# A change to a kernel

A Trainium2 kernel in Tile for eight cores. Each change is traced through the code before it is run; then its result is given, and at the end why.

## The inputs

From the reference program:

~~~python
kernel_name = 'mk_hybrid_d1_jaxref_r8_85cd35'
~~~

The reference program's inputs, by name, type and shape, before any split over the cores:

~~~text
L0_attn_a_x: bfloat16 [2, 2048, 128]
L0_attn_a_Wqkv: bfloat16 [384, 128]
L0_attn_a_Wproj: bfloat16 [128, 128]
L0_attn_a_bproj: bfloat16 [128]
L0_attn_b_W_pe: bfloat16 [8, 62]
L0_attn_b_b_pe: bfloat16 [62]
L0_attn_b_stt_energy: bfloat16 [1, 16, 1, 31]
L0_attn_b_W_fc: bfloat16 [128, 128]
L0_attn_b_gamma: bfloat16 [128]
L0_attn_b_beta: bfloat16 [128]
L0_ffn_ln_gamma: bfloat16 [128]
L0_ffn_ln_beta: bfloat16 [128]
L0_ffn_router_w: bfloat16 [8, 128]
L0_ffn_w12: bfloat16 [8, 1024, 128]
L0_ffn_w3: bfloat16 [8, 128, 512]
~~~

## The kernel

This version passes the check below. Parts that the changes do not touch are left out, as marked.

~~~python
from contextlib import ExitStack, contextmanager
import concourse.bass as bass
from concourse import mybir
from concourse.libnrt import PhysicalAddress, get_dma_mask_from_physical
from concourse.masks import make_identity
from concourse.replica_groups import logical_to_physical_core_id
BF = mybir.dt.bfloat16
F32 = mybir.dt.float32
I32 = mybir.dt.int32
U32 = mybir.dt.uint32
AF = mybir.ActivationFunctionType
ALU = mybir.AluOpType
AX = mybir.AxisListType
ET = mybir.EngineType
ALL = [list(range(8))]
NT = 4
CAP = 1280.0
def input_shard_spec():
    return {
        "L0_attn_a_x": ("core_a", ("core_b", "hbm"), None),
        "L0_ffn_w12": (None, ("core_a", "core_b", "hbm"), None),
        "L0_ffn_w3": (None, ("core_a", "core_b", "hbm"), None),
    }
def kernel(tc, ins, outs):
    nc = tc.nc
    ins = {k: v[:] for k, v in ins.items()}
    V, S, G, T = nc.vector, nc.scalar, nc.gpsimd, nc.tensor
    def flat(ap):
        return ap.rearrange("p a b -> p (a b)")
    @contextmanager
    def after(*engines):
        with ExitStack() as st:
            for e in engines:
                prev = next((i for i in reversed(nc.cur_bb.bb.instructions) if i.engine == e), None)
                if prev is not None:
                    st.enter_context(tc.issue_after(prev))
            yield
    @contextmanager
    def ordered(*engines):
        bb = nc.cur_bb
        last = bb.bb.instructions[-1]
        yield
        assert nc.cur_bb is bb
        traced = bb.bb.instructions
        start = next(k for k in reversed(range(len(traced))) if traced[k] is last) + 1
        prev = {}
        for i in traced[start:]:
            if i.engine in engines:
                if i.engine in prev:
                    tc.add_manual_dep(i, prev[i.engine].name, mybir.DependencyInfo(mybir.DependencyClass.NoSync, mybir.DependencyReason.DATA), reason="ordered")
                prev[i.engine] = i
    def spin(n, ps):
        for _ in range(n):
            T.matmul(ps, ident[:], mask8[:].rearrange("p a b -> p (a b)").unsqueeze(1).broadcast_to([128, 2, 128]), start=True, stop=True, skip_group_check=True)
    def warm(n, bank):
        jk = banks[bank].tile([128, 2, 128], F32, name="jk", tag="bank")
        spin((n + 1) // 2, jk[:])
    STRICT = (ET.PE, ET.DVE, ET.Activation)
# ... lines 59 to 63 left out
    ):
        banks = [psum.enter_context(tc.psum_pool(name=f"bank{i}", bufs=1, reuse_waits="tile")) for i in range(8)]
        class Rot:
            def __init__(self, *idx):
                self.idx, self.k = idx, 0
            def tile(self, shape, dtype, name, tag=None):
                p = banks[self.idx[self.k % len(self.idx)]]
                self.k += 1
                return p.tile(shape, dtype, name=name, tag="bank")
        xb = cp.tile([128, NT, 128], BF, name="xb")
        nc.sync.dma_start(out=xb[:].rearrange("p (a b) c -> p a (b c)", b=2), in_=ins["L0_attn_a_x"].rearrange("o (a p b) c -> p (o a) (b c)", p=128, b=2))
        wq_raw = cp.tile([128, 3, 128], BF, name="wq_raw")
        nc.scalar.dma_start(out=wq_raw[:], in_=ins["L0_attn_a_Wqkv"].rearrange("(j e) c -> e j c", e=128))
        w12_raw = cp.tile([128, 8, 128], BF, name="w12_raw")
        nc.sync.dma_start(out=w12_raw[:], in_=ins["L0_ffn_w12"].rearrange("e f d -> f e d"))
        w3_raw = cp.tile([128, 512], BF, name="w3_raw")
        nc.scalar.dma_start(out=w3_raw[:], in_=ins["L0_ffn_w3"].rearrange("e d f -> (e d) f"))
        wp_raw = cp.tile([128, 128], BF, name="wp_raw")
        nc.sync.dma_start(out=wp_raw[:], in_=ins["L0_attn_a_Wproj"])
        bproj_row = cp.tile([1, 128], BF, name="bproj_row")
        nc.sync.dma_start(out=bproj_row[:], in_=ins["L0_attn_a_bproj"].unsqueeze(0))
        ident = cp.tile([128, 128], BF, name="ident")
        make_identity(nc, ident[:])
        eps = cp.tile([128, 3], F32, name="eps")
        for i, v in enumerate((1e-5, 1e-10, 1e-6)):
            V.memset(eps[:, i : i + 1], v)
        nident = cp.tile([128, 128], BF, name="nident")
        ones = cp.tile([128, 128], BF, name="ones")
        V.memset(ones[:], 1.0)
        maskh = cp.tile([128, 16], BF, name="maskh")
# ... lines 94 to 96 left out
        mask8 = cp.tile([128, 16, 8], BF, name="mask8")
        G.tensor_copy(mask8[:], maskh[:].unsqueeze(2).broadcast_to([128, 16, 8]))
        pid = G.partition_id()
        i8 = cp.tile([128, 8], I32, name="i8")
        G.iota(i8[:], pattern=[[1, 8]], base=0, channel_multiplier=0)
        r8 = cp.tile([128, 8], F32, name="r8")
        G.tensor_copy(r8[:], i8[:])
        i84 = cp.tile([128, 2, 4], I32, name="i84")
        G.iota(i84[:], pattern=[[0, 2], [1, 4]], base=0, channel_multiplier=0)
        q8 = cp.tile([128, 8], F32, name="q8")
        G.tensor_copy(q8[:], flat(i84[:]))
        pidf = cp.tile([128, 1], F32, name="pidf")
        G.tensor_copy(pidf[:], r8[:, bass.ds(pid, 1)])
        qf = cp.tile([128, 1], F32, name="qf")
        G.tensor_copy(qf[:], q8[:, bass.ds(pid, 1)])
        b4f = cp.tile([128, 1], F32, name="b4f")
        G.tensor_tensor(b4f[:], pidf[:], qf[:], ALU.subtract)
        b4e = cp.tile([128, 1], F32, name="b4e")
        G.tensor_scalar(b4e[:], b4f[:], 4.0, None, ALU.add)
        ge4 = cp.tile([128, 8], F32, name="ge4")
        G.tensor_scalar(ge4[:], r8[:], b4f[:], None, ALU.is_ge)
        sel_bt = cp.tile([128, 8], F32, name="sel_bt")
        G.tensor_scalar(sel_bt[:], r8[:], b4e[:], None, ALU.is_lt)
        G.tensor_tensor(sel_bt[:], sel_bt[:], ge4[:], ALU.mult)
        def stat_tiles(nm):
            return (
                op.tile([128, NT, 6], F32, name=nm + "st"),
                op.tile([128, NT, 2], F32, name=nm + "mv"),
                op.tile([128, NT], F32, name=nm + "rs"),
            )
        def stat(s, xt, n):
            V.bn_stats(s[0][:, n, :], xt[:, n, :])
            V.bn_aggr(s[1][:, n, :], s[0][:, n, :])
        def rstd(s, mul, which, a=0, b=NT):
            S.activation(s[2][:, a:b], s[1][:, a:b, 1], AF.Abs_reciprocal_sqrt, bias=eps[:, which : which + 1], scale=mul)
        def preload(func, after):
            d = wp.tile([128, 1], F32, name="dummy")
            S.activation(d[:], after, func)
        def norm(out, xt, s, n, eng=None):
            (eng or V).tensor_scalar(out, xt, s[1][:, n, 0:1], s[2][:, n : n + 1], ALU.subtract, ALU.mult)
        def late_consts(c):
            tri2 = c["tri2"] = cp.tile([128, 2, 256], BF, name="tri2")
            for b in range(2):
                G.affine_select(out=tri2[:, b, :].rearrange("p (u v) -> p u v", u=2), in_=ones[:].unsqueeze(1).broadcast_to([128, 2, 128]), pattern=[[128, 2], [1, 128]], compare_op=ALU.is_ge, fill=0.0, base=-b, channel_multiplier=-2)
            pm1f = cp.tile([128, 1], F32, name="pm1f")
            G.tensor_scalar(pm1f[:], pidf[:], -1.0, None, ALU.add)
            selp = c["selp"] = cp.tile([128, 2, 8], F32, name="selp")
            G.tensor_tensor(selp[:, 0], sel_lt[:], ge4[:], ALU.mult)
# ... lines 145 to 147 left out
            base_s = cp.tile([128, 1], F32, name="base_s")
            G.tensor_scalar(base_s[:], qf[:], 512.0, None, ALU.mult)
            iu = cp.tile([128, 5], I32, name="iu")
            G.iota(iu[:], pattern=[[128, 5]], base=-29, channel_multiplier=1)
            cntf = cp.tile([128, 5], F32, name="cntf")
            G.tensor_scalar(cntf[:], iu[:], base_s[:], None, ALU.add)
            posm = cp.tile([128, 1], F32, name="posm")
            G.tensor_scalar(posm[:], cntf[:, 0:1], 0.5, None, ALU.is_gt)
            G.tensor_scalar(cntf[:, 0:1], cntf[:, 0:1], 1.0, None, ALU.max)
            c["cntf"], c["posm"] = cntf, posm
            c["invc"] = cp.tile([128, 640], F32, name="invc")
            wblk = c["wblk"] = cp.tile([128, 62, 16], BF, name="wblk")
            G.tensor_tensor(wblk[:], wpe_rep[:].unsqueeze(2).broadcast_to([128, 62, 16]), maskh[:].unsqueeze(1).broadcast_to([128, 62, 16]), ALU.mult)
            bpeh = cp.tile([1, 62], BF, name="bpeh")
            G.tensor_copy(bpeh[:, 31:62], bpe_row[:, 31:62])
            G.tensor_scalar(bpeh[:, 0:31], bpe_row[:, 0:31], 0.5, None, ALU.mult)
            c["brow"] = cp.tile([128, 62, 16], BF, name="brow")
            c["bpeh"] = bpeh
            c["sttk"] = cp.tile([128, 31, 16], BF, name="sttk")
            CW = c["CW"] = cp.tile([128, 16, 8, 2, 9], BF, name="CW")
            cwo = c["cwo"] = cp.tile([128, 128], BF, name="cwo")
            G.memset(cwo[:], 1.0)
            band = c["band"] = cp.tile([128, 192], BF, name="band")
            bnd = cp.tile([64, 192], BF, name="bnd")
# ... lines 172 to 175 left out
            c["we"] = [cp.tile([128, 8, 64], BF, name=f"we{n}") for n in range(NT)]
            for n in range(NT):
                G.memset(c["we"][n][:, :, 62:64], 0.0)
            c["oall"] = op.tile([128, 8, 2, 256], BF, name="oall")
            c["cid"] = cp.tile([128, 544, 2], BF, name="cid")
            G.memset(c["cid"][:, 542:544, :], 0.0)
        def late_pieces(c):
            rcn = cp.tile([128, 5], F32, name="rcn")
            dg = c["dg"] = cp.tile([128, 5, 128], F32, name="dg")
            def counts():
                V.reciprocal(rcn[:], c["cntf"][:])
                V.tensor_tensor(rcn[:, 0:1], rcn[:, 0:1], c["posm"][:], ALU.mult)
            def diag(*js):
                def f():
                    for j in js:
                        G.tensor_scalar(dg[:, j, :], identf[:], rcn[:, j : j + 1], None, ALU.mult)
                return f
            def one(i):
                return lambda: G.tensor_scalar(c["CW"][:, :, :, i, 8:9].rearrange("p a b c -> p (a b) c"), c["cwo"][:].unsqueeze(2), par[:, i : i + 1], None, ALU.mult)
            def brow():
                G.tensor_scalar(nident[:], ident[:], -1.0, None, ALU.mult)
                G.memset(c["brow"][:], 0.0)
                G.tensor_copy(c["brow"][0:1], c["bpeh"][:].unsqueeze(2).broadcast_to([1, 62, 16]))
            def sttk():
                G.tensor_copy(c["sttk"][:], stt_hk[:].rearrange("p h k -> p k h"))
            return {11: brow, 12: sttk, 13: counts, 15: diag(0), 17: diag(1), 18: diag(2), 20: diag(3), 22: diag(4), 26: one(0), 28: one(1)}
        rep8 = cp.tile([8, 16, 8], BF, name="rep8")
        G.tensor_copy(rep8[:], ident[0:8, 0:8].unsqueeze(1).broadcast_to([8, 16, 8]))
        wf_raw = cp.tile([128, 128], BF, name="wf_raw")
        rt_raw = cp.tile([8, 128], BF, name="rt_raw")
        lngb_b = cp.tile([128, 2], BF, name="lngb_b")
        wpe8 = cp.tile([8, 62], BF, name="wpe8")
        bpe_row = cp.tile([1, 62], BF, name="bpe_row")
        stt_hk = cp.tile([128, 16, 31], BF, name="stt_hk")
        gb_bc = cp.tile([128, 2, 128], BF, name="gb_bc")
# ... lines 211 to 220 left out
        W12 = cp.tile([128, 8, 8, 128], BF, name="W12")
        W3 = cp.tile([128, 8, 4, 128], BF, name="W3")
        kve = op.tile([128, 8, 9], F32, name="kve")
        x1 = op.tile([128, NT, 128], F32, name="x1")
        s1 = stat_tiles("m1")
        C = {}
        identf = cp.tile([128, 128], F32, name="identf")
        lngb = cp.tile([128, 2], F32, name="lngb")
        ebase = cp.tile([128, 4], F32, name="ebase")
        onesf = cp.tile([128, 128], F32, name="onesf")
        tri_s = cp.tile([128, 128], BF, name="tri_s")
        tri = cp.tile([128, 128], BF, name="tri")
        sel_lt = cp.tile([128, 8], F32, name="sel_lt")
        wpe_rep = cp.tile([128, 62], BF, name="wpe_rep")
        wfcT = cp.tile([128, 128], BF, name="wfcT")
        rtT = cp.tile([128, 8], BF, name="rtT")
        par = cp.tile([128, 2], F32, name="par")
        alt = cp.tile([1, 2, 128], BF, name="alt")
        def pool_consts():
            make_identity(nc, identf[:])
            G.tensor_copy(lngb[:], lngb_b[:])
            G.memset(onesf[:], 1.0)
            G.memset(ebase[:], 2.718281828459045)
            G.affine_select(out=tri[:], in_=ones[:], pattern=[[1, 128]], compare_op=ALU.is_ge, fill=0.0, base=0, channel_multiplier=-1)
            G.affine_select(out=tri_s[:], in_=ones[:], pattern=[[1, 128]], compare_op=ALU.is_ge, fill=0.0, base=-1, channel_multiplier=-1)
            G.tensor_scalar(sel_lt[:], r8[:], pidf[:], None, ALU.is_lt)
        pp0, pp1, pj0, pj1, pt_ = Rot(0, 1), Rot(3, 4), Rot(2), Rot(5), Rot(6, 7)
        if True:
            wqT = cp.tile([128, 3, 128], BF, name="wqT")
            xn = op.tile([128, NT, 128], BF, name="xn")
            xnT = op.tile([128, 512], BF, name="xnT")
            phik = op.tile([128, NT, 128], BF, name="phik")
            vx = op.tile([128, NT, 129], BF, name="vx")
            phiq = op.tile([128, 512], BF, name="phiq")
            w12m = cp.tile([128, 8, 128], BF, name="w12m")
            w3m = cp.tile([128, 4, 128], BF, name="w3m")
            wprojT = cp.tile([128, 128], BF, name="wprojT")
            kvm = op.tile([128, 16, 8], F32, name="kvm")
            kvs = op.tile([128, 9], F32, name="kvs")
            sa = stat_tiles("a")
            def phi_act(ps):
                e = wp.tile([128, 512], BF, name="phie", bufs=3)[:, 0 : ps.shape[1]]
                S.activation(e, ps, AF.Exp)
                return e
            def phi_dve(out, ps, e):
                V.tensor_scalar(e, e, 1.0, None, ALU.min)
                V.scalar_tensor_tensor(out, ps, 0.0, e, ALU.max, ALU.add)
            with ordered(*STRICT):
                preload(AF.Abs_reciprocal_sqrt, eps[:, 0:1])
                pt = pt_.tile([128, 1024], BF, name="pt", tag="t")
# ... lines 271 to 280 left out
                ptx = [pt_.tile([128, 1024], BF, name=f"ptx{i}", tag="t") for i in range(2)]
# ... lines 282 to 286 left out
                kps = [p_.tile([128, 2, 128], F32, name=f"kps{i}", tag="p") for i, p_ in enumerate((pp0, pp1))]
                for n in range(NT):
                    T.matmul(kps[n // 2][:, n % 2, :], xnT[:, 128 * n : 128 * n + 128], wqT[:, 1, :], start=True, stop=True)
                vps = pp0.tile([128, 512], F32, name="vps", tag="p")
# ... lines 291 to 296 left out
                pt12 = pt_.tile([128, 1024], BF, name="pt12", tag="t")
# ... lines 298 to 300 left out
                qps = pp1.tile([128, 512], F32, name="qps", tag="p")
                T.matmul(qps[:], wqT[:, 0, :], xnT[:], start=True, stop=True)
                kvps = pp0.tile([128, 129], F32, name="kvps", tag="p")
# ... lines 304 to 306 left out
                V.tensor_copy(kvs[:, 8:9], kvps[:, 128:129])
                V.tensor_reduce(kvs[:, 0:8], kvm[:].rearrange("p h m -> p m h"), AX.X, ALU.add)
                eq = phi_act(qps[:])
                phi_dve(phiq[:], qps[:], eq)
                pt3 = pt_.tile([128, 1024], BF, name="pt3", tag="t")
# ... lines 312 to 317 left out
                prj = [p_.tile([128, 2, 128], F32, name=f"prj{i}", tag="prj") for i, p_ in enumerate((pj0, pj1))]
# ... lines 319 to 322 left out
                ptw = pt_.tile([128, 1024], BF, name="ptw", tag="t")
# ... lines 324 to 328 left out
                wrp = pp1.tile([128, 64], F32, name="wrp", tag="p")
# ... lines 330 to 339 left out
                def send12(i):
                    cc.remote_dma_broadcast_einops(W12[:, :, 2 * i : 2 * i + 2, :], w12m[:, 2 * i : 2 * i + 2, :], remote_sem=s[i], repeat="R p e f -> S p R e f")
# ... lines 342 to 353 left out
            with ordered(*STRICT):
                kvt = op.tile([128, 8, 9], F32, name="kvt")
                V.tensor_tensor(kvt[:], kve[:], sel_bt[:].unsqueeze(2).broadcast_to([128, 8, 9]), ALU.mult)
                kvsum = op.tile([128, 9], F32, name="kvsum")
                V.tensor_reduce(kvsum[:], kvt[:].rearrange("p r f -> p f r"), AX.X, ALU.add)
                KS = op.tile([128, 128], BF, name="KS")
                V.tensor_scalar(KS[:], flat(mask8[:]), kvsum[:, 8:9], None, ALU.mult)
                warm(14, 6)
                KV = op.tile([128, 16, 8], BF, name="KV")
                V.tensor_tensor(KV[:], kvsum[:, 0:8].unsqueeze(1).broadcast_to([128, 16, 8]), mask8[:], ALU.mult)
                attT = op.tile([128, 512], BF, name="attT")
                dn, oo = [], []
                for i in range(2):
                    d_ = (pp0, pp1)[i].tile([128, 256], F32, name=f"dn{i}", tag="p")
                    T.matmul(d_[:], KS[:], phiq[:, 256 * i : 256 * i + 256], start=True, stop=True)
                    dn.append(d_)
                for i in range(2):
                    o_ = (pp0, pp1)[i].tile([128, 256], F32, name=f"oo{i}", tag="p")
                    T.matmul(o_[:], flat(KV[:]), phiq[:, 256 * i : 256 * i + 256], start=True, stop=True)
                    oo.append(o_)
                warm(18, 6)
                for i in range(2):
                    cs_ = slice(256 * i, 256 * i + 256)
                    dq = wp.tile([128, 256], F32, name="dq")
# ... lines 378 to 391 left out
                xh1 = op.tile([128, NT, 128], F32, name="xh")
                def x1_copy(i):
                    S.copy(x1[:, 2 * i : 2 * i + 2, :], prj[i][:])
                for n in range(NT):
                    norm(xh1[:, n, :], prj[n // 2][:, n % 2, :], s1, n)
        def moe(xh, nm, xin, done, hook=None, first=None, act_half=1, split=False, ahead=2):
            pg, pu, pm = Rot(0, 1, 2), Rot(3, 4, 5), Rot(6, 7)
            items = [(e, c, None) for e in range(7) for c in range(4)]
            items += [(7, (0, 1), 0), (7, (2, 3), 0), (7, (0, 1), 1), (7, (2,), 1), (7, (3,), 1)] if split else [(7, c, None) for c in range(4)]
            N = len(items)
            at = [0.0]
            for it in items:
                at.append(at[-1] + (1.0 if it[2] is None else 0.5 * len(it[1])))
            cols = lambda a: slice(0, 512) if a is None else slice(256 * a, 256 * a + 256)
            tiles = lambda a: range(NT) if a is None else range(2 * a, 2 * a + 2)
            with ordered(*STRICT):
                ptf = [pm.tile([128, 256], F32, name=f"ptf{i}", tag="m") for i in range(2)]
                xT = op.tile([128, 512], BF, name="xT")
                xTb = op.tile([128, 512], F32, name="xTb")
                xlo = op.tile([128, 512], BF, name="xlo")
# ... lines 412 to 415 left out
                def early_mm(ks, half=slice(0, 256)):
                    for k in ks:
                        early[k] = (pg.tile([128, 512], F32, name="g", tag="g"), pu.tile([128, 512], F32, name="u", tag="u"))
                        if not act_half and k == 0:
                            spin(3, early[k][0][:, 256:512].rearrange("p (a b) -> p a b", a=2))
                        for j in range(2):
                            T.matmul(early[k][j][:, half], W12[:, 4 * j + k, 0, :], xT[:, half], start=True, stop=True)
                for i in range(2):
                    half = slice(256 * i, 256 * i + 256)
                    for n in () if act_half else tiles(i):
                        T.transpose(ptf[i][:, 128 * (n % 2) : 128 * (n % 2) + 128], xh[:, n, :], identf[:])
                    if i == 1:
                        S.activation(xT[:, half], ptf[i][:], AF.Identity, bias=lngb[:, 1:2], scale=lngb[:, 0:1])
                    else:
                        V.tensor_scalar(xT[:, half], ptf[i][:], lngb[:, 0:1], lngb[:, 1:2], ALU.mult, ALU.add)
                    if i == 0 and act_half:
                        early_mm(range(ahead))
                    elif i and not act_half:
                        early_mm(range(ahead))
                if first is not None:
                    for i in range(2):
                        first(i)
                for i in range(2):
                    G.tensor_scalar(xTb[:, 256 * i : 256 * i + 256], xT[:, 256 * i : 256 * i + 256], lngb[:, 1:2], None, ALU.subtract)
                hs, ys, finished = {}, {}, []
                gate = op.tile([128, NT, 8], F32, name="gate")
                acc = op.tile([128, NT, 128], F32, name=nm + "acc")
                def ffn1(k):
                    e, c, a = items[k]
                    if a is not None:
                        w = 256 * len(c)
                        g = pg.tile([128, 512], F32, name="g", tag="g")[:, 0:w]
                        u = pu.tile([128, 512], F32, name="u", tag="u")[:, 0:w]
                        for o, b in ((g, 0), (u, 4)):
                            for i, ci in enumerate(c):
                                T.matmul(o[:, 256 * i : 256 * i + 256], W12[:, b + ci, e, :], xT[:, cols(a)], start=True, stop=True)
                        sg = wp.tile([128, 512], BF, name="sg", bufs=4)[:, 0:w]
                        S.activation(sg, g, AF.Silu)
                        hs[k] = sg, u
                        return
                    t = cols(a)
                    w = t.stop - t.start
                    g0, u0 = early.pop(k, (None, None))
                    v = slice(256, 512) if g0 else slice(0, w)
                    t = slice(256, 512) if g0 else t
                    g = (g0 or pg.tile([128, 512], F32, name="g", tag="g"))[:, 0:w]
                    T.matmul(g[:, v], W12[:, c, e, :], xT[:, t], start=True, stop=True)
                    sg = wp.tile([128, 512], BF, name="sg", bufs=4)[:, 0:w]
                    S.activation(sg, g, AF.Silu)
                    u = (u0 or pu.tile([128, 512], F32, name="u", tag="u"))[:, 0:w]
                    T.matmul(u[:, v], W12[:, 4 + c, e, :], xT[:, t], start=True, stop=True)
                    if k == 31 and not split:
                        ub = wp.tile([128, 256], BF, name="ub")
                        S.copy(ub[:], u[:, 256:512])
                        u = u, ub
                    if k in (1, 3, 5, 7):
                        ub = wp.tile([128, 512], BF, name="ub")
                        S.copy(ub[:], u)
                        u = ub[:]
                    hs[k] = sg, u
                def hmul(k):
                    sg, u = hs[k]
                    h = wp.tile([128, 512], BF, name="h", bufs=9)[:, 0 : sg.shape[1]]
                    if k == 31 and not split:
                        V.tensor_tensor(h[:, 0:256], sg[:, 0:256], u[0][:, 0:256], ALU.mult)
                        h1 = wp.tile([128, 256], BF, name="h1", bufs=1)
                        G.tensor_tensor(h1[:], sg[:, 256:512], u[1][:], ALU.mult)
                        hs[k] = h, h1
                        return
                    V.tensor_tensor(h, sg, u, ALU.mult)
                    hs[k] = h
                def ffn2(k):
                    e, c, a = items[k]
                    if a == 1 and c[0] == 0:
                        ys[e] = pu.tile([128, NT, 128], F32, name="yl", tag="u")
                    elif e not in ys:
                        ys[e] = pm.tile([128, NT, 128], F32, name="y", tag="m")
                    y = ys[e]
                    if k == 31 and not split:
                        return
                    h = hs.pop(k)
                    cc_ = (c,) if a is None else c
                    for j, ci in enumerate(cc_):
                        for i, n in enumerate(tiles(a)):
                            T.matmul(y[:, n, :], h[:, 256 * j + 128 * i : 256 * j + 128 * i + 128], W3[:, :, ci, 16 * e : 16 * e + 16], start=(ci == 0 and i == 0), stop=(ci == 3), skip_group_check=True)
                    if cc_[-1] == 3:
                        finished.append((e, a))
                yws = {}
                def evacuate(e, i):
                    y = ys[e]
                    if i == 0 or e not in yws:
                        yws[e] = wp.tile([128, NT, 128], F32, name="yw", bufs=3)
                    for n in (2 * i, 2 * i + 1):
                        S.activation(yws[e][:, n, :], y[:, n, :], AF.Copy, scale=gate[:, n, e : e + 1])
                    if e >= 5:
                        half = slice(2 * i, 2 * i + 2)
                        G.tensor_tensor(acc[:, half, :], yws[e][:, half, :], acc[:, half, :], ALU.add)
                    elif i == 1:
                        G.tensor_tensor(acc[:], yws[e][:], (xin if e == 0 else acc)[:], ALU.add)
                lg = pm.tile([128, NT, 8], F32, name="lg", tag="m")
                cps = pm.tile([128, NT + 1, 8], F32, name="cps", tag="m")
                lgs = op.tile([128, NT, 8], F32, name="lgs")
                srt = op.tile([128, NT, 8], F32, name="srt")
                sri = op.tile([128, NT, 8], U32, name="sri")
                idx = op.tile([128, NT, 2], F32, name="idx")
                oh = op.tile([128, 2, NT, 8], F32, name="oh")
                mask = op.tile([128, NT, 8], BF, name="mask")
                posl = op.tile([128, NT + 1, 8], F32, name="posl")
                cev = op.tile([128, 8, 8], F32, name=nm + "cev")
                d2 = op.tile([128, NT], F32, name="d2")
                sm = op.tile([128, NT], F32, name="sm")
                p12 = op.tile([128, 2, NT], F32, name="p12")
                gw = op.tile([128, 2, NT, 8], F32, name="gw")
                cm = op.tile([128, 8, 8], F32, name="cm")
                pre = op.tile([128, 8], F32, name="pre")
                kept = op.tile([128, NT, 8], F32, name="kept")
                def r_low(i):
                    if True:
                        V.scalar_tensor_tensor(xlo[:, 256 * i : 256 * i + 256], ptf[i][:], lngb[:, 0:1], xTb[:, 256 * i : 256 * i + 256], ALU.mult, ALU.subtract)
                def r_logits(i):
                    for n in (2 * i, 2 * i + 1):
                        T.matmul(lg[:, n, :], xT[:, 128 * n : 128 * n + 128], rtT[:], start=True, stop=False)
                        T.matmul(lg[:, n, :], xlo[:, 128 * n : 128 * n + 128], rtT[:], start=False, stop=True)
                def r_max():
                    V.tensor_scalar(lgs[:], lg[:], -1e4, 1e4, ALU.max, ALU.min)
                    for n in range(NT):
                        V.max(srt[:, n, :], lgs[:, n, :])
                def r_index():
                    for n in range(NT):
                        V.max_index(sri[:, n, :], srt[:, n, :], lgs[:, n, :])
                    G.tensor_copy(idx[:], sri[:, :, 0:2])
                def r_onehot():
                    V.tensor_tensor(
                        oh[:].rearrange("p k n e -> p n k e"),
                        r8[:].unsqueeze(1).unsqueeze(1).broadcast_to([128, NT, 2, 8]),
                        idx[:].unsqueeze(3).broadcast_to([128, NT, 2, 8]),
                        ALU.is_equal,
                    )
                    G.tensor_tensor(mask[:], oh[:, 0], oh[:, 1], ALU.add)
                def r_count():
                    with after(ET.Pool):
                        G.tensor_tensor(d2[:], srt[:, :, 1], srt[:, :, 0], ALU.subtract)
                        G.tensor_tensor(d2[:], ebase[:], d2[:], ALU.pow)
                        G.tensor_scalar(sm[:], d2[:], 1.0, 1e-12, ALU.add, ALU.add)
                    for n in range(NT):
                        T.matmul(cps[:, NT, :], ones[:], mask[:, n, :], start=(n == 0), stop=(n == NT - 1))
                    for n in range(NT):
                        a, b = divmod(n, 2)
                        for m in range(2 * a):
                            T.matmul(cps[:, n, :], ones[:], mask[:, m, :], start=(m == 0), stop=False)
                        T.matmul(cps[:, n, :], (tri if b else tri_s)[:], mask[:, 2 * a, :], start=(a == 0), stop=False)
                        T.matmul(cps[:, n, :], tri_s[:], mask[:, 2 * a + 1, :], start=False, stop=True)
                def r_exchange():
                    V.tensor_copy(posl[:], cps[:])
                    with tc.collective(replica_groups=ALL, shared_outs=[cev[:]], sems=1) as cc:
                        (rsem,) = cc.sems
                        cc.remote_dma_broadcast_einops(cev[:], posl[:, NT, :], remote_sem=rsem, repeat="R p f -> S p R f")
                        cc.wait_inc(rsem, 16, acquire=[cev[:]])
                def r_gate():
                    V.reciprocal(p12[:, 0], sm[:])
                    G.tensor_tensor(p12[:, 1], d2[:], p12[:, 0], ALU.mult)
                    G.tensor_tensor(gw[:], oh[:], p12[:].unsqueeze(3).broadcast_to([128, 2, NT, 8]), ALU.mult)
                    G.tensor_tensor(gate[:], gw[:, 0], gw[:, 1], ALU.add)
                def r_prefix():
                    G.tensor_tensor(cm[:], cev[:], sel_lt[:].unsqueeze(2).broadcast_to([128, 8, 8]), ALU.mult)
                    V.tensor_reduce(pre[:], cm[:].rearrange("p r e -> p e r"), AX.X, ALU.add)
                    V.tensor_scalar(pre[:], pre[:], -1.0, CAP - 0.5, ALU.mult, ALU.add)
                def r_kept():
                    V.tensor_tensor(kept[:], posl[:, 0:NT, :], pre[:].unsqueeze(1).broadcast_to([128, NT, 8]), ALU.is_lt)
                    G.tensor_tensor(gate[:], gate[:], kept[:], ALU.mult)
                steps = {1: [lambda: r_low(0)], 2: [lambda: r_logits(0), lambda: r_low(1)], 3: [lambda: r_logits(1), r_max], 4: [r_index], 5: [r_onehot], 6: [r_count], 7: [r_exchange], 8: [r_gate], 9: [r_prefix], 10: [r_kept]}
                todo, k2, freed = [], 0, {-2: 0, -1: 0}
                for j in range(N + 4):
                    k = at[min(j, N)] + 0.5 * max(0, j - N) * (2 - split)
                    if j < N:
                        ffn1(j)
                    for f in steps.get(j, []):
                        f()
                    if 1 <= j <= N:
                        hmul(j - 1)
                    if j >= 11:
                        for e, a in [f for f in finished]:
                            if e < 6:
                                todo += [(e, 0), (e, 1)]
                            elif e == 6 and split:
                                todo.append((6, 0))
                            elif e == 6 and j >= 32:
                                for n in (0, 1):
                                    V.scalar_tensor_tensor(acc[:, n, :], ys[6][:, n, :], gate[:, n, 6:7], acc[:, n, :], ALU.mult, ALU.add)
                                evacuate(6, 1)
                            elif e == 7:
                                assert not todo or split
                                done(a, ys[7], acc, gate)
                            else:
                                continue
                            finished.remove((e, a))
                        if split and j == N:
                            for n in (2, 3):
                                V.scalar_tensor_tensor(acc[:, n, :], ys[6][:, n, :], gate[:, n, 6:7], acc[:, n, :], ALU.mult, ALU.add)
                        for _ in range(2 if j < 13 else 1):
                            if todo:
                                e, i = todo.pop(0)
                                evacuate(e, i)
                                if i == 1:
                                    freed[e] = k + 2
                    n2 = 0
                    lag = (3 if k < 28 else 1) if split else (3 if k < 28 else 4)
                    while k2 < min(N, j) and at[k2] <= k - lag and (items[k2][0] in ys or freed.get(items[k2][0] - 2, 99) <= k) and (n2 < 2 or k > 29):
                        ffn2(k2)
                        k2 += 1
                        n2 += 1
                    if hook and j in hook:
                        with after(ET.Pool, ET.SP):
                            hook[j]()
                assert k2 == N, k2
                def last(a):
                    for b in range(2):
                        T.matmul(ys[7][:, 2 * a + b, :], hs[31][a][:, 128 * b : 128 * b + 128], W3[:, :, 3, 112:128], start=False, stop=True, skip_group_check=True)
                if not split:
                    done(ys[7], acc, gate, last)
                else:
                    for e, a in finished:
                        assert e == 7
                        done(a, ys[7], acc, gate)
        x2 = op.tile([128, NT, 128], F32, name="x2")
        sb = stat_tiles("b")
        def done1(y, acc, gate, last):
            last(0)
            last(1)
            preload(AF.Abs_reciprocal_sqrt, eps[:, 0:1])
            def add(n):
                V.scalar_tensor_tensor(x2[:, n, :], y[:, n, :], gate[:, n, 7:8], acc[:, n, :], ALU.mult, ALU.add)
            def bn(n):
                V.bn_stats(sb[0][:, n, :], x2[:, n, :])
            def ag(n):
                V.bn_aggr(sb[1][:, n, :], sb[0][:, n, :])
            for f, n in ((add, 0), (add, 1), (bn, 0), (add, 2), (bn, 1), (ag, 0), (add, 3), (ag, 1), (bn, 2), (bn, 3), (ag, 2), (ag, 3)):
                f(n)
                if f is ag and n % 2:
                    rstd(sb, 1.0, 0, n - 1, n + 1)
        moe(xh1, "m1", x1, done1, late_pieces(C), x1_copy)
        x3 = op.tile([128, NT, 128], F32, name="x3")
        s2 = stat_tiles("m2")
        tri2, selp, invc, wblk, brow, sttk, _, CW, band, cid = (C[k] for k in ("tri2", "selp", "invc", "wblk", "brow", "sttk", "par", "CW", "band", "cid"))
        xh2 = op.tile([128, NT, 128], F32, name="xh2")
        dg = C["dg"]
        pg, pu, pt_, pm = Rot(0, 1), Rot(2, 3), Rot(4, 5), Rot(6, 7)
        with ordered(*STRICT):
            ipss = []
            for h_ in range(2):
                ips = pt_.tile([128, 512], F32, name="ips", tag="m")
                w_ = 512 if h_ == 0 else 128
                T.matmul(ips[:, 0:w_], onesf[:], dg[:].rearrange("p a b -> p (a b)")[:, 512 * h_ : 512 * h_ + w_], start=True, stop=True)
                ipss.append(ips)
            for h_ in range(2):
                w_ = 512 if h_ == 0 else 128
                S.copy(invc[:, 512 * h_ : 512 * h_ + w_], ipss[h_][:, 0:w_])
            preload(AF.Tanh, sb[2][:, 2:3])
            warm(8, 0)
            ybh = op.tile([128, NT, 128], BF, name="ybh")
            ybl = op.tile([128, NT, 128], BF, name="ybl")
            yb = op.tile([128, NT, 128], F32, name="yb")
            x2b = op.tile([128, NT, 128], F32, name="x2b")
            cs = pm.tile([128, 512], F32, name="cs", tag="m")
            for n in range(NT):
                norm(ybh[:, n, :], x2[:, n, :], sb, n)
                a, b = divmod(n, 2)
                if n == 2:
                    for m in range(2):
                        T.matmul(cs[:, 256:512], ybh[:, m, :], ones[:].unsqueeze(1).broadcast_to([128, 2, 128]), start=(m == 0), stop=False)
                T.matmul(cs[:, 256 * a : 256 * a + 256], ybh[:, n, :], tri2[:, b, :], start=(n == 0), stop=(b == 1))
            warm(8, 1)
            tail = op.tile([128, 30], F32, name="tail")
            V.tensor_copy(tail[:], cs[:, 482:512])
            te = op.tile([128, 8, 30], F32, name="te")
            with tc.collective(replica_groups=ALL, shared_outs=[te[:]], sems=1) as cc:
                (rsem,) = cc.sems
                cc.remote_dma_broadcast_einops(te[:], tail[:], remote_sem=rsem, repeat="R p f -> S p R f")
                with after(ET.Pool):
                    norm(yb[:, 0, :], x2[:, 0, :], sb, 0, G)
                cc.wait_inc(rsem, 16, acquire=[te[:]])
            gps, dpss, ths, ens = [], [], {}, {}
            def g_mm(n):
                gp = pg.tile([128, 496], F32, name="gp", tag="g")
                T.matmul(gp[:], ones[:], brow[:, 31:62, :].rearrange("p k h -> p (k h)"), start=True, stop=False)
                gps.append(gp)
            def d_mm(n):
                dps = pu.tile([128, 496], F32, name="dps", tag="u")
                T.matmul(dps[:], ones[:], brow[:, 0:31, :].rearrange("p k h -> p (k h)"), start=True, stop=False)
                dpss.append(dps)
            def bias_mm(n):
                g_mm(n)
                d_mm(n)
            eps_ = {}
            def e_stt(n):
                eps_[n] = banks[(7, 6, 4, 5)[n]].tile([128, 31, 16], F32, name="ep", tag="bank")
                T.matmul(eps_[n][:], ident[:], sttk[:], start=True, stop=False, skip_group_check=True)
            bias_mm(0)
            bias_mm(1)
            e_stt(0)
            warm(10, 5)
            jp = op.tile([128, 2, 8], F32, name="jp")
            pre2 = op.tile([128, 2], F32, name="pre2")
            ciT = op.tile([128, 512], BF, name="ciT")
            cih = op.tile([128, 30], BF, name="cih")
            V.tensor_tensor(jp[:], te[:, :, 29].unsqueeze(1).broadcast_to([128, 2, 8]), selp[:], ALU.mult)
            V.tensor_reduce(pre2[:], jp[:], AX.X, ALU.add)
            for n in range(NT):
                V.scalar_tensor_tensor(ciT[:, 128 * n : 128 * n + 128], cs[:, 128 * n : 128 * n + 128], pre2[:, 0:1], invc[:, 30 + 128 * n : 158 + 128 * n], ALU.add, ALU.mult)
            vpid = V.partition_id()
            prev = (vpid + 7) % 8
            V.scalar_tensor_tensor(cih[:], te[:, bass.ds(prev, 1), :].rearrange("p a f -> p (a f)"), pre2[:, 1:2], invc[:, 0:30], ALU.add, ALU.mult)
            cidf = cid[:].rearrange("p u i -> p (u i)")
            def windows_pe(hb):
                pw = banks[6 - hb].tile([128, 8, 128], BF, name="pw", tag="bank")
                for b in range(8):
                    w0 = 64 * (8 * hb + b)
                    T.transpose(pw[:, b, :], cidf[:, w0 : w0 + 128], ident[:])
                return pw
            def windows_act(hb, pw, i, eng):
                pwv = pw[:].rearrange("p b (i q d) -> p b i q d", i=2, q=8)[:, :, i]
                dst = CW[:, 8 * hb : 8 * hb + 8, :, i, 0:8]
                if eng is S:
                    S.activation(dst, pwv, AF.Copy, scale=par[:, i : i + 1])
                else:
                    eng.tensor_scalar(dst, pwv, par[:, i : i + 1], None, ALU.mult)
            cv = op.tile([128, NT, 128], BF, name="cv")
            cvT = op.tile([128, 512], BF, name="cvT")
            vg = op.tile([128, NT, 128], F32, name="vg")
            sc = stat_tiles("c")
            Bts = []
            def gate_mm(n):
                T.matmul(gps[n][:], ciT[:, 128 * n : 128 * n + 128], wblk[:, 31:62, :].rearrange("p k h -> p (k h)"), start=False, stop=True)
            def dyn_mm(n):
                T.matmul(dpss[n][:], ciT[:, 128 * n : 128 * n + 128], wblk[:, 0:31, :].rearrange("p k h -> p (k h)"), start=False, stop=True)
            def e_tanh(n):
                ths[n] = wp.tile([128, 496], BF, name="th")
                S.activation(ths[n][:], gps[n][:], AF.Tanh, scale=0.5)
            def e_mul(n):
                ens[n] = wp.tile([128, 31, 16], BF, name="en", bufs=4)
                V.scalar_tensor_tensor(ens[n][:].rearrange("p k h -> p (k h)"), ths[n][:], 1.0, dpss[n][:], ALU.add, ALU.mult)
            def e_add(n):
                T.matmul(eps_[n][:], ident[:], ens[n][:], start=False, stop=True, skip_group_check=True)
            mxs = {}
            def e_max(n):
                mxs[n] = wp.tile([128, 16], BF, name="mx", bufs=4)
                V.tensor_reduce(mxs[n][:], eps_[n][:].rearrange("p k h -> p h k"), AX.X, ALU.max)
            def e_sub(n):
                T.matmul(eps_[n][:], nident[:], mxs[n][:].unsqueeze(1).broadcast_to([128, 31, 16]), start=False, stop=True, skip_group_check=True)
            def e_exp(n):
                S.activation(wes[n][:, :, 0:62].rearrange("p q j -> p j q"), eps_[n][:].rearrange("p k (i q) -> p (k i) q", i=2), AF.Exp)
            wes, wps, wTs, ats = C["we"], {}, {}, {}
            def w_trans(n):
                wps[n] = banks[n % 2].tile([128, 8, 128], BF, name="wps", tag="bank")
                for q in range(4):
                    T.transpose(wps[n][:, q, :], wes[n][:, 2 * q : 2 * q + 2, :].rearrange("p q j -> p (q j)"), ident[:])
            def w_copy(n, eng):
                if n % 2 == 0:
                    wTs[n // 2] = wp.tile([128, 2, 4, 128], BF, name="wT")
                (eng.copy if eng is S else eng.tensor_copy)(wTs[n // 2][:, n % 2], wps[n][:, 0:4, :])
            shs = {}
            def w_shift(a, hf):
                wv = wTs[a][:].rearrange("p n c (b t) -> p t (n c) b", t=32)
                for r in range(2):
                    shs[a, hf, r] = banks[(2, 3, 7, 4)[2 * hf + r]].tile([128, 16, 8, 4], F32, name="sh", tag="bank")
                for k in range(16):
                    t = 16 * hf + k
                    for r in range(2):
                        rows = slice(64 * r, 64 * r + 64)
                        T.matmul(shs[a, hf, r][:, k], band[rows, 62 - 2 * t : 190 - 2 * t], wv[rows, t], start=True, stop=True, tile_position=(64 * r, 0), skip_group_check=True)
            def w_at(a, hf, r, eng):
                if a not in ats:
                    ats[a] = wp.tile([128, 2, 4, 2, 4, 32], BF, name="at")
                dst = ats[a][:, :, :, r, :, 16 * hf : 16 * hf + 16].rearrange("p n c b t -> p (n c) b t")
                (eng.copy if eng is S else eng.tensor_copy)(dst, shs[a, hf, r][:].rearrange("p t c b -> p c b t"))
            gate_mm(0)
            dyn_mm(0)
# ... lines 793 to 853 left out
            G.tensor_tensor(ybl[:], yb[:], ybh[:], ALU.subtract)
            G.tensor_tensor(x2b[:], x2[:], gb_bc[:, 1:2, :].broadcast_to([128, NT, 128]), ALU.add)
            fcs, pos, ptcs = {}, {}, {}
            def c_res(a):
                fc = banks[a].tile([128, 2, 128], F32, name="fc", tag="bank")
                for y in (ybh, ybl):
                    T.matmul(fc[:], ident[:], y[:, a : a + 2, :], start=(y is ybh), stop=False, skip_group_check=True)
                for n in (a, a + 1):
                    fcs[n] = fc[:, n - a, :]
            def c_conv(n, w=0):
                at = ats[n // 2][:, n % 2].rearrange("p c r b t -> p (c r) b t")
                bank = banks[(6, 6, 5, 6)[n]].tile([128, 512], F32, name="po", tag="bank")
                pos[n] = po = bank[:, 0:144].rearrange("p (q i m) -> p q i m", q=8, i=2)
                spin(w, bank[:, 256:512].rearrange("p (a b) -> p a b", a=2))
                for q in range(8):
                    for b in range(4):
                        T.matmul(po[32 * b : 32 * b + 32, q].rearrange("p i m -> p (i m)"), at[:, q, b, :], CW[:, 4 * n + b, q].rearrange("p i m -> p (i m)"), start=True, stop=True, tile_position=(0, 32 * b))
            def c_norm(n):
                po = pos[n]
                rc = wp.tile([128, 8, 2], F32, name="rc")
                V.reciprocal(rc[:], po[:, :, :, 8])
                V.tensor_tensor(cv[:, n, :].rearrange("p (i q d) -> p q i d", i=2, q=8), po[:, :, :, 0:8], rc[:].unsqueeze(3).broadcast_to([128, 8, 2, 8]), ALU.mult)
            def c_ft(n, w=0):
                ptcs[n] = banks[1].tile([128, 1024], BF, name="ptc", tag="bank")
                for _ in range(w):
                    T.transpose(ptcs[n][:, 512:640], ident[:], ident[:])
                T.transpose(ptcs[n][:, 0:128], cv[:, n, :], ident[:])
                S.copy(cvT[:, 128 * n : 128 * n + 128], ptcs[n][:, 0:128])
            def c_fm(n):
                a, b = divmod(n, 2)
                T.matmul(fcs[n], cvT[:, 256 * a + b : 256 * a + 256 : 2], wfcT[:], start=False, stop=True, skip_group_check=True)
            def c_stat(a):
                for n in (a, a + 1):
                    V.bn_stats(sc[0][:, n, :], fcs[n])
                for n in (a, a + 1):
                    V.bn_aggr(sc[1][:, n, :], sc[0][:, n, :])
            def c_rs(a):
                rstd(sc, 1.0, 2, a, a + 2)
            def c_vg(*ns):
                for n in ns:
                    V.scalar_tensor_tensor(vg[:, n, :], fcs[n], sc[1][:, n, 0:1], gb_bc[:, 0, :], ALU.subtract, ALU.mult)
            def c_x3_pool(a):
                ns = slice(a, a + 2)
                G.tensor_tensor(vg[:, ns, :], vg[:, ns, :], sc[2][:, ns].unsqueeze(2).broadcast_to([128, 2, 128]), ALU.mult)
                G.tensor_tensor(x3[:, ns, :], vg[:, ns, :], x2b[:, ns, :], ALU.add)
            def c_x3(a):
                for n in (a, a + 1):
                    V.scalar_tensor_tensor(x3[:, n, :], vg[:, n, :], sc[2][:, n : n + 1], x2b[:, n, :], ALU.mult, ALU.add)
            def c_x3s(a):
                for n in (a, a + 1):
                    V.bn_stats(s2[0][:, n, :], x3[:, n, :])
                for n in (a, a + 1):
                    V.bn_aggr(s2[1][:, n, :], s2[0][:, n, :])
                rstd(s2, 1.0 + 1e-5, 1, a, a + 2)
            nb = op.tile([128, 2], F32, name="nb")
            def c_xh_act():
                V.scalar_tensor_tensor(nb[:], s2[1][:, 0:2, 0], -1.0, s2[2][:, 0:2], ALU.mult, ALU.mult)
                for n in range(2):
                    S.activation(xh2[:, n, :], x3[:, n, :], AF.Identity, bias=nb[:, n : n + 1], scale=s2[2][:, n : n + 1])
            def c_xh(a):
                for n in (a, a + 1):
                    norm(xh2[:, n, :], x3[:, n, :], s2, n)
# ... lines 916 to 954 left out
        ob = op.tile([128, NT, 128], BF, name="ob")
        def done2(a, y, acc, gate):
            for n in (2 * a, 2 * a + 1):
                V.scalar_tensor_tensor(ob[:, n, :], y[:, n, :], gate[:, n, 7:8], acc[:, n, :], ALU.mult, ALU.add)
        moe(xh2, "m2", x3, done2, act_half=0, split=True, ahead=3)
        oall = C["oall"]
        of = outs[0][:].rearrange("b (r a p e) c -> p (b r) a (e c)", r=4, a=2, e=2)
        with tc.collective(replica_groups=ALL, shared_outs=[oall[:]], sems=4) as cc:
            for arm in tc.SwitchCoreId([ET.Pool, ET.SP]):
# ... lines 964 to 966 left out
                def addr(r):
                    return PhysicalAddress.from_phys(logical_to_physical_core_id(base + r, node), node_id=node)
                def mask(r):
                    return get_dma_mask_from_physical(addr(r).phys, addr(0).phys)
                root = addr(0)
                for a in range(2 if rank else 0):
                    cc.remote_dma(oall[:, rank, a], ob[:, 2 * a : 2 * a + 2, :].rearrange("p b c -> p (b c)"), remote_sem=cc.sems[2 * a + rank // 4], pid=root.pnc, routing_id=root.rid, dma_engine_mask=mask(rank))
                if rank == 0:
# ... lines 975 to 983 left out
~~~

## The check

Each version is built for the chip and then run in the instruction-level simulator with its race detector on. The run must end, and the outputs must be finite and agree with the reference within bounds. A version can fail by a data race, a semaphore race, a deadlock, NaN or inf, wrong values, a read of memory that it has not written, or a refusal by the build. The simulator fills memory that was never written with NaN and refuses most reads of bytes that still belong to an earlier tile. Tile gives a tile its slot at its first write; tiles of one tag take their slots in the order in which the code first writes them, while other ready work may be reordered; a deadlock over slots is found when the kernel is built.

## Change 1, to the kernel above

~~~diff
--- before.py
+++ after.py
@@ -585,7 +585,7 @@
                     G.tensor_tensor(gate[:], gate[:], kept[:], ALU.mult)
                 steps = {1: [lambda: r_low(0)], 2: [lambda: r_logits(0), lambda: r_low(1)], 3: [lambda: r_logits(1), r_max], 4: [r_index], 5: [r_onehot], 6: [r_count], 7: [r_exchange], 8: [r_gate], 9: [r_prefix], 10: [r_kept]}
                 todo, k2, freed = [], 0, {-2: 0, -1: 0}
-                for j in range(N + 4):
+                for j in range(N - 3 if split else N + 4):
                     k = at[min(j, N)] + 0.5 * max(0, j - N) * (2 - split)
                     if j < N:
                         ffn1(j)
@@ -597,21 +597,13 @@
                         for e, a in [f for f in finished]:
                             if e < 6:
                                 todo += [(e, 0), (e, 1)]
-                            elif e == 6 and split:
-                                todo.append((6, 0))
                             elif e == 6 and j >= 32:
                                 for n in (0, 1):
                                     V.scalar_tensor_tensor(acc[:, n, :], ys[6][:, n, :], gate[:, n, 6:7], acc[:, n, :], ALU.mult, ALU.add)
                                 evacuate(6, 1)
-                            elif e == 7:
-                                assert not todo or split
-                                done(a, ys[7], acc, gate)
                             else:
                                 continue
                             finished.remove((e, a))
-                        if split and j == N:
-                            for n in (2, 3):
-                                V.scalar_tensor_tensor(acc[:, n, :], ys[6][:, n, :], gate[:, n, 6:7], acc[:, n, :], ALU.mult, ALU.add)
                         for _ in range(2 if j < 13 else 1):
                             if todo:
                                 e, i = todo.pop(0)
@@ -627,16 +619,35 @@
                     if hook and j in hook:
                         with after(ET.Pool, ET.SP):
                             hook[j]()
+                if split:
+                    assert k2 == N - 5 and not finished[1:], (k2, finished)
+                    def acc6(n):
+                        V.scalar_tensor_tensor(acc[:, n, :], ys[6][:, n, :], gate[:, n, 6:7], acc[:, n, :], ALU.mult, ALU.add)
+                    ffn1(N - 3)
+                    acc6(0)
+                    hmul(N - 4)
+                    for e, i in todo:
+                        evacuate(e, i)
+                    ffn1(N - 2)
+                    acc6(1)
+                    hmul(N - 3)
+                    ffn1(N - 1)
+                    ffn2(N - 5)
+                    hmul(N - 2)
+                    hmul(N - 1)
+                    evacuate(6, 1)
+                    ffn2(N - 4)
+                    y0 = ys[7]
+                    for k2 in range(N - 3, N):
+                        ffn2(k2)
+                    done(0, y0, acc, gate)
+                    done(1, ys[7], acc, gate)
+                    return
                 assert k2 == N, k2
                 def last(a):
                     for b in range(2):
                         T.matmul(ys[7][:, 2 * a + b, :], hs[31][a][:, 128 * b : 128 * b + 128], W3[:, :, 3, 112:128], start=False, stop=True, skip_group_check=True)
-                if not split:
-                    done(ys[7], acc, gate, last)
-                else:
-                    for e, a in finished:
-                        assert e == 7
-                        done(a, ys[7], acc, gate)
+                done(ys[7], acc, gate, last)
         x2 = op.tile([128, NT, 128], F32, name="x2")
         sb = stat_tiles("b")
         def done1(y, acc, gate, last):
~~~

### Trace

1. The diff, hunk by hunk.
- Loop bound: `range(N - 3 if split else N + 4)`. Only the split call (`"m2"`) gets shorter.
- Three branches removed: `(6, 0)` into `todo`; the `e == 7` call of `done`; the `j == N` accumulation of `ys[6]` tiles 2, 3 on `V`.
- Tail added under `if split:`. It touches `ys[6]`, `ys[7]`, `acc`, `gate`, tags `g`, `u`, `m` (banks 0-2, 3-5, 6-7), `sg`, `h`, `yw`, and ends in `return`.
- The last `done` call becomes unconditional for the non-split case.

2. Constants. For split, `items` has 28 + 5 = 33 entries, so N = 33. Item 28 is (7,(0,1),0), 29 is (7,(2,3),0), 30 is (7,(0,1),1), 31 is (7,(2,),1), 32 is (7,(3,),1). The loop runs j = 0..29, giving `ffn1` 0..29 and `hmul` 0..28. The tail adds `ffn1` 30, 31, 32; `hmul` 29, 30, 31, 32; `ffn2` 28, 29, and 30..32. Every index occurs once, provided the loop leaves k2 = 28.

3. Does `assert k2 == N - 5 and not finished[1:]` hold? Run k2 by hand, with k = j throughout.
- j = 3..10: lag 3 gives items 0..7, one per trip.
- j = 11: `todo` receives e = 0 and 1, two are popped, `freed[0]` = 13. Item 8 is held back.
- j = 12: `freed[1]` = 14.
- j = 13: items 8, 9. j = 14: items 10, 11; e = 2 finishes.
- j = 15: (2,0), item 12 (`freed[1]` = 14). j = 16: (2,1), `freed[2]` = 18, item 13. j = 17, 18: items 14, 15.
- j = 19: (3,0), item 16. j = 20: `freed[3]` = 22. j = 22: item 19.
- j = 23: (4,0), item 20. j = 24: `freed[4]` = 26. j = 26: item 23; e = 5 finishes.
- j = 27: (5,0), item 24 (26 <= 27). j = 28: (5,1), `freed[5]` = 30; lag becomes 1, limit 27, so items 25, 26 until n2 = 2.
- j = 29: item 27, then item 28 has `at` = 28 <= 28 but needs `freed[5]` <= 29, and it is 30. The loop stops.
So k2 = 28, `finished` = [(6, None)], `todo` = []. Both halves of the assert hold, and `for e, i in todo` makes no trips.

4. Do the removed branches lose a contribution of expert 6? Previously tiles 0, 1 went through `evacuate(6, 0)` and tiles 2, 3 through `V`. Now `acc6(0)` and `acc6(1)` add tiles 0, 1, and `evacuate(6, 1)` scales tiles 2, 3 and adds `half = slice(2, 4)` on `G`, because `e >= 5`. Each tile is added once. `yws[6]` does not exist beforehand, but `if i == 0 or e not in yws` creates it. Only its tiles 2, 3 are written and only those are read, so no unwritten bytes are touched.

5. Is `ys[6]` complete when `acc6(0)` reads it? Its last matmuls are `ffn2(27)` at j = 29, traced earlier and ordered by Tile's dependency on the tile. The previous writes of `acc` are the e = 5 `G.tensor_tensor` additions at j = 27 and 28, and `acc6` reads and rewrites `acc` after them under the same tracking. The ACT reads in `evacuate(6, 1)` and the DVE reads in `acc6` share bank 6; the Trainium skill's PSUM page says reads by two engines of the same bank and quadrant also collide, but Tile serialises same-bank pairs within a tensor. The DVE instruction has one PSUM tensor input, `ys[6]`; `gate` is a pointer scalar and `acc` is in SBUF. Legal.

6. PSUM slots of `g` and `u`. Three `early` pairs take banks 0-2 and 3-5, and `ffn1(0..2)` reuse them, so `ffn1(k)` uses banks k % 3 and 3 + k % 3.
- u30 takes bank 3 after u27; `hmul(27)` ran at j = 28.
- u31 takes bank 4 after u28; `hmul(28)` ran at j = 29.
- u32 takes bank 5 after u29; `hmul(N - 4)` = `hmul(29)` stands before `ffn1(32)`.
- `yl` is the 34th `pu` tile, bank 3, after u30; `hmul(N - 3)` = `hmul(30)` stands before `ffn2(30)`.
- g30, g31, g32 need the Silu reads of 27, 28, 29, all earlier on ACT.
Every release precedes its next writer in traced order.

7. Slots of `m`: ptf0, ptf1, lg, cps take 6, 7, 6, 7; then `ys[0..7]` alternate, so `ys[6]` is in bank 6 and `ys[7]` (half 0) in bank 7 after `ys[5]`. The last reads of `ys[5]` are `evacuate(5, 1)` at j = 28, before `ffn2(28)`.

8. Can the ordered queues form a cycle? PE: ffn1 30, 31, 32, ffn2 28..32. DVE: acc6(0), hmul 29, acc6(1), hmul 30, 31, 32, done. ACT: Silu 30, 31, 32, two Copies. u32 on PE waits hmul 29, which needs Silu 29 and u29 from the loop. hmul 32 needs u32, later than hmul 29. `ffn2(30)` needs hmul 30. `sg` with 4 buffers: Silu 32 waits hmul 28, done. `h` with 9 buffers: h32 reuses h23, read by `ffn2(23)`. `yw` with 3 buffers reuses expert 3's slot, long consumed. All edges point backwards in the trace.

9. Which tile does `done` get? `ys[7]` is rebound by `ffn2(30)` to `yl`. `y0 = ys[7]` is taken after `ffn2(29)` and before the loop, so it is the bank 7 tile with columns 0, 1 written by c = 0..3. `ys[7]` afterwards is `yl`, with tiles 2, 3. `done2` reads exactly tiles `2 * a` and `2 * a + 1`. The start flags: `ci == 0 and i == 0` clears the bank's bits once, and the second tile overwrites where bits are clear, as the Trainium skill's PSUM page states for groups on disjoint columns. No other group is open in bank 7 or bank 3.

10. Accumulator before `done`: `done(0)` needs acc6(0) and acc6(1); `done(1)` needs the Pool addition of `evacuate(6, 1)`. All are traced before, with Tile waits on `acc`.

11. Does `return` inside `with ordered(*STRICT)` skip the ordering? The generator is resumed after its `yield` on a normal return, so the edges are still added. Nothing of `moe` follows that block for split.

12. Non-split path: bound N + 4 unchanged. `ffn2(31)` returns before appending, so no (7, ...) reaches `finished` and the removed `e == 7` branch never served it. `last` and `done1` are as before. The left-out lines around `early` and the sends are not altered.

13. Weighing: no fault emerged. The riskiest new access is `yl` taking bank 3 while u30 might still be read; `hmul(N - 3)` standing before the `ffn2` loop closes it. The tightest count is the assert, which holds because `freed[5]` = 30 bars item 28 at j = 29. The forecast is that the version passes.

Verdict before the run: it passes the check (chance of passing: 92 in 100).

### Result

The version passed the check.

## Why change 1 passed

A near version read memory that it had not written, or went out of bounds:

~~~text
concourse.bass_interp.WorkerFailure: Worker process crashed during simulation: 1 (exit code 1), 2 (exit code 1), 3 (exit code 1), 4 (exit code 1), 5 (exit code 1), 6 (exit code 1), 7 (exit code 1), 8 (exit code 1)
Worker 1 raised RuntimeError: Attempt to read data for psum tensor yl_2176 (id: 220) accessed memory that's potentially conflicting with
- u_2134 (line 72, id: 214)
(The other workers' errors are in this exception's `raised`, and on stderr.)
~~~

From that version to this one:

~~~diff
--- before.py
+++ after.py
@@ -637,8 +637,10 @@
                     hmul(N - 1)
                     evacuate(6, 1)
-                    for k2 in range(N - 4, N):
+                    ffn2(N - 4)
+                    y0 = ys[7]
+                    for k2 in range(N - 3, N):
                         ffn2(k2)
-                    for a in range(2):
-                        done(a, ys[7], acc, gate)
+                    done(0, y0, acc, gate)
+                    done(1, ys[7], acc, gate)
                     return
                 assert k2 == N, k2
~~~

The easiest place to break was the second `ys[7]`. Expert 7 has two output tiles: `ffn2(28)` makes `y` in bank 7 for tiles 0 and 1, and `ffn2(30)` rebinds `ys[7]` to `yl`, the 34th `u`-tag tile, in bank 3, where matmuls write only tiles 2 and 3. `done2` reads tiles `2 * a` and `2 * a + 1`. In this version `y0 = ys[7]` stands between `ffn2(N - 4)` and the loop, so `done(0, y0, acc, gate)` reads bank 7 and `done(1, ys[7], acc, gate)` reads `yl`.

The near version finished all of `ffn2` first and then called `done(a, ys[7], acc, gate)` for both halves. `done(0, ...)` therefore read tiles 0 and 1 of `yl`, which nothing had written under that name. Those bytes still belonged to a `u` tile, likely that of `ffn1(30)`, the previous one in bank 3 and 512 columns wide. The message names exactly this: a read of `yl_2176` conflicting with `u_2134`. The deciding rule, that the simulator refuses most reads of bytes that still belong to an earlier tile, comes from the check, and the message shows that this read is one of them. The rebinding comes from the code.

The old loop called `done(0, ...)` at j = 31, ahead of the `ffn2(30)` of the same trip and so before the rebinding; the kernel above, which passes the check, has that order.

On a chip. No chip run of this version is shown, and a pass in the simulator leaves that open.

The trace in hindsight. The forecast was right. Step 9 decided it: `y0` is taken after `ffn2(29)` and before `ffn2(30)` rebinds `ys[7]`. The recount of step 3 agrees: `freed[5]` is 30, so item 28 is barred at j = 29, k2 ends at 28 and `finished` holds only `(6, None)`. The banks of steps 6 and 7 also agree. Step 13 names the reuse of bank 3 after u30 as the riskiest access; the near version failed on the rebinding instead, which step 9 had closed. The pass settles the build assert and the slot order of steps 6 to 8. The bank counts of steps 6 and 7 assume that the left-out lines 412 to 415 take no tile of those tags.

To carry over. When a change moves the consumers of a dictionary entry past a loop that rebinds that entry, check which tile each consumer then receives and whether every slice it reads was written under that tile's name.
